# A change to a kernel

A Trainium2 kernel in Tile for eight cores. Each change is traced through the code before it is run; then its result is given, and at the end why.

## The inputs

From the reference program:

~~~python
kernel_name = 'mk_cond_seq_d2_seqx_r4_20015c'
~~~

The reference program's inputs, by name, type and shape, before any split over the cores:

~~~text
x: bfloat16 [8, 512, 288]
cond_1152: bfloat16 [8, 288]
L0_cond_P: bfloat16 [288, 64]
L0_cond_W: bfloat16 [2016, 288]
L0_cond_b: bfloat16 [2016]
L1_cond_w_adaln: bfloat16 [288, 1728]
L1_cond_b_adaln: bfloat16 [1728]
L1_cond_w_qkv: bfloat16 [288, 864]
L1_cond_b_qkv: bfloat16 [864]
L1_cond_w_proj: bfloat16 [288, 288]
L1_cond_b_proj: bfloat16 [288]
L1_cond_w_gate: bfloat16 [288, 4]
L1_cond_w1: bfloat16 [4, 288, 1152]
L1_cond_b1: bfloat16 [4, 1152]
L1_cond_w2: bfloat16 [4, 1152, 288]
L1_cond_b2: bfloat16 [4, 288]
~~~

## The kernel

This version passes the check below. Parts that the changes do not touch are left out, as marked.

~~~python
import numpy as np
from concourse import mybir
import concourse.bass as bass
F = mybir.dt.float32
BF = mybir.dt.bfloat16
H = mybir.dt.float16
I32 = mybir.dt.int32
A = mybir.AluOpType
AF = mybir.ActivationFunctionType
AX = mybir.AxisListType
PSUM = bass.MemoryType.PSUM
C8 = ("core_a", "core_b", "hbm")
NEWTON = 5
PRE = 3
# ... lines 15 to 29 left out
def kernel(tc, ins, outs):
    nc = tc.nc
    V, S, T, G, SY = nc.vector, nc.scalar, nc.tensor, nc.gpsimd, nc.sync
# ... lines 33 to 36 left out
    mm = T.matmul
    x_in, cond_in = ins["x"], ins["cond_1152"]
    vdram = nc.dram_tensor("vflat", [8, 252], F, kind="Internal")
    with tc.tile_pool(name="res", bufs=1) as res, tc.tile_pool(name="wk", bufs=2) as wk:
# ... lines 41 to 43 left out
        S.dma_start(out=cond_sb[:], in_=cond_in[:, :])
# ... lines 45 to 47 left out
        S.dma_start(out=W_sb[:], in_=ins["L0_cond_W"][:, :].rearrange("(t p) c -> p t c", p=126))
# ... lines 49 to 111 left out
        on = res.tile([128, 4, 288], H, name="on")
# ... lines 113 to 117 left out
        gmsa = res.tile([128, 288], F, name="gmsa")
        gmlp = res.tile([128, 288], F, name="gmlp")
# ... lines 120 to 164 left out
        with tc.tile_pool(name="p1", bufs=2) as p1, \
             tc.tile_pool(name="ps1", bufs=1, space=PSUM) as ps1:
# ... lines 167 to 170 left out
            def at(t, fn):
                plan.append((t, seq[0], fn))
                seq[0] += 1
# ... lines 174 to 182 left out
            def v_b():
                wt_ps = ps1.tile([96, 3, 256], BF, name="wt_ps", tag="mi")
# ... lines 185 to 189 left out
                S.copy(WT[:], wt_ps[:, :, 0:252])
                sct_ps = ps1.tile([96, 3, 8], H, name="sct_ps", tag="mi2")
# ... lines 192 to 196 left out
            def v_c():
                v_ps = ps1.tile([8, 252], F, name="v_ps", tag="mi")
# ... lines 199 to 202 left out
                S.copy(vs[:], v_ps[:])
# ... lines 204 to 222 left out
            at(10.5, p_early)
            at(11.0, v_a)
            at(11.2, v_b)
            at(14.0, v_c)
            at(15.9, v_d)
            at(38.0, p_late)
            def n_gram():
                g_ps = ps1.tile([64, 64], F, name="g_ps", tag="ch")
# ... lines 231 to 241 left out
            def n_pt():
                pt_ps = ps1.tile([64, 288], BF, name="pt_ps", tag="mi2")
                for c in range(3):
                    T.transpose(out=pt_ps[:, 96 * c:96 * c + 96], in_=P_sb[:, c, :], identity=identb[0:96, 0:96])
                PT = res.tile([64, 288], F, name="PT")
                S.copy(PT[:], pt_ps[:])
                R["PTh"] = p1.tile([64, 64], H, name="PTh", bufs=1)
                G.tensor_copy(R["PTh"][:], PT[:, 0:64])
                R["PT"] = PT
            def n_init():
# ... lines 252 to 254 left out
                gd_ps = ps1.tile([64, 64], F, name="gd_ps", tag="ch")
# ... lines 256 to 261 left out
            def n_h1():
                t_ps = ps1.tile([64, 64], F, name="t_ps", tag="ch")
# ... lines 264 to 266 left out
                m_ps = ps1.tile([64, 64], F, name="m_ps", tag="ch2")
                mm(m_ps[:], lhsT=idf, rhs=idm3, start=True, stop=False)
                R["T"], R["mps"] = T_sb, m_ps
            def n_h2(half=False):
                def f():
                    Cm, m_ps = R["C"], R["mps"]
                    mm(m_ps[:], lhsT=Cm[:], rhs=R["T"][:], start=False, stop=True)
                    x_ps = ps1.tile([64, 64], F, name="x_ps", tag="xp")
                    mm(x_ps[:], lhsT=Cm[:], rhs=R["X"][:], start=True, stop=True)
                    Cn = p1.tile([64, 64], F, name="Cn", tag="Cm", bufs=3)
                    V.tensor_tensor(out=Cn[:], in0=m_ps[:], in1=cmask, op=A.mult)
                    Mn = p1.tile([64, 64], F, name="Mn", tag="Msb", bufs=2)
                    S.copy(Mn[:], m_ps[:])
                    if half:
                        R["Xh"] = p1.tile([64, 64], H, name="Xh", bufs=1)
                        R["Ch"] = p1.tile([64, 64], H, name="Ch", bufs=1)
                        S.copy(R["Xh"][:], x_ps[:])
                        V.tensor_copy(R["Ch"][:], Cn[:])
                    Xn = p1.tile([64, 64], F, name="Xn", tag="X", bufs=3)
                    S.copy(Xn[:], x_ps[:])
                    R["X"], R["C"], R["M"] = Xn, Cn, Mn
                return f
            def w_early_a():
                xt_ps = ps1.tile([64, 64], F, name="waxt", tag="mi2")
                mm(xt_ps[:], lhsT=R["Xh"][:], rhs=R["Ch"][:], start=True, stop=True)
                R["XTh"] = p1.tile([64, 64], H, name="XTh", bufs=1)
                S.copy(R["XTh"][:], xt_ps[:])
            def w_early_b():
                w_ps = ps1.tile([64, 128], F, name="waw", tag="mi2")
                mm(w_ps[:, 0:64], lhsT=R["PTh"][:], rhs=R["XTh"][:], start=True, stop=True)
                mm(w_ps[:, 64:128], lhsT=R["XTh"][:], rhs=R["PTh"][:], start=True, stop=True)
                R["wah"] = p1.tile([64, 128], H, name="waWWh", bufs=1)
                S.copy(R["wah"][:], w_ps[:])
            def n_xt(nm):
                def f():
                    xt_ps = ps1.tile([64, 64], F, name=nm + "xt", tag="xp")
                    mm(xt_ps[:], lhsT=R["X"][:], rhs=R["C"][:], start=True, stop=True)
                    XT = p1.tile([64, 64], F, name=nm + "XT", bufs=1)
                    S.copy(XT[:], xt_ps[:])
                    R[nm] = XT
                return f
            def n_w(nm, full):
                def f():
                    XT, PT = R[nm], R["PT"]
                    w_ps = ps1.tile([64, 128], F, name=nm + "w", tag="xp")
                    mm(w_ps[:, 0:64], lhsT=PT[:, 0:64], rhs=XT[:], start=True, stop=True)
                    mm(w_ps[:, 64:128], lhsT=XT[:], rhs=PT[:, 0:64], start=True, stop=True)
                    WWh = p1.tile([64, 128], H, name=nm + "WWh", bufs=1)
                    S.copy(WWh[:], w_ps[:])
                    R[nm + "h"] = WWh
                    if full:
                        WW = p1.tile([64, 128], F, name="WW", bufs=1)
                        S.copy(WW[:], w_ps[:])
                        R["WW"] = WW
                return f
            at(13.5, n_gram)
            at(14.6, n_pt)
            at(15.3, n_init)
            def x_t(k):
                def f():
                    if k == 0:
                        R["xT"] = p1.tile([96, 3, 512], BF, name="xT", bufs=1)
                    xt = ps1.tile([96, 512], BF, name="xt", tag="mi")
                    for c in range(4):
                        T.transpose(out=xt[:, 128 * c:128 * c + 128], in_=x_sb[:, c, 96 * k:96 * k + 96], identity=identb[:])
                    S.copy(R["xT"][:, k, :], xt[:])
                return f
            HS = 0.95
            t = 16.3
            for it in range(NEWTON - 1):
                if it == 2:
                    at(t - 0.1, w_early_a)
                    at(t + 0.45, w_early_b)
                at(t, n_h1)
                at(t + HS, n_h2(it == 1))
                if it < 3:
                    at(t + HS + 0.05, x_t(it))
                t += 2 * HS
            def n_check():
                d_ = p1.tile([64, 64], F, name="mchk", bufs=1)
                G.tensor_tensor(out=d_[:], in0=R["M"][:], in1=idm3, op=A.subtract)
                G.tensor_tensor(out=d_[:], in0=d_[:], in1=idf, op=A.subtract)
                G.tensor_tensor(out=d_[:], in0=d_[:], in1=d_[:], op=A.mult)
                R["mchk"] = d_
            def n_check2():
                mx_ = p1.tile([64, 1], F, name="mchx", bufs=1)
                V.tensor_reduce(out=mx_[:], in_=R["mchk"][:], axis=AX.X, op=A.add)
# ... lines 354 to 360 stand in the diff
                state["n"] = state.get("n", 0) + 1
                tag = "sw" if state["n"] % 2 else ("ex" if key == "wah" else "xp")
                s_ps = ps1.tile([64, 128], F, name="s_ps", tag=tag)
                if key == "WW":
                    mm(s_ps[:], lhsT=idf, rhs=R["WW"][:], start=True, stop=False)
                else:
                    mm(s_ps[:], lhsT=identh[0:64, 0:64], rhs=R[key][:], start=True, stop=False)
                state["s_ps"] = s_ps
            def sweep(key, lowout, last=False, ahead=None):
                def f():
                    if not state:
                        src = R[key]
                    else:
                        if "s_ps" not in state:
                            start_w(key)
                        s_ps = state.pop("s_ps")
                        Ln, Un = state["L"], state["U"]
                        mm(s_ps[:, 0:64], lhsT=Ln[:], rhs=Un[:], start=False, stop=False)
                        mm(s_ps[:, 64:128], lhsT=Un[:], rhs=Ln[:], start=False, stop=True)
                        if ahead:
                            start_w(ahead)
                        src = s_ps
                    v_ = p1.tile([64, 1], F, name="v_", tag="v_", bufs=3)
                    jk = p1.tile([64, 64], F, name="junk2", tag="junk")
                    V.tensor_tensor_reduce(out=jk[:], in0=src[:, 0:64], in1=idf, op0=A.mult, op1=A.add,
                                           scale=0.5, scalar=-0.5, accum_out=v_[:])
                    state["vp"], state["v"] = state.get("v"), v_
                    if last:
                        return
                    dt = H if lowout else F
                    Un = p1.tile([64, 64], dt, name="Un", tag="Un" + str(lowout))
                    V.tensor_tensor(out=Un[:], in0=src[:, 0:64], in1=mU, op=A.mult)
                    hp = p1.tile([64, 1], F, name="hp", tag="hp")
                    V.tensor_scalar(out=hp[:], in0=v_[:], scalar1=-0.5, scalar2=v_[:, 0:1], op0=A.is_ge, op1=A.add)
                    rr = p1.tile([64, 1], F, name="rr", tag="rr")
                    V.reciprocal(rr[:], hp[:])
                    Ln = p1.tile([64, 64], dt, name="Ln", tag="Ln" + str(lowout))
# ... lines 398 to 407 stand in the diff
                ts += SWEEP
            for i in range(N32):
                at(ts, sweep("WW", False, last=(i == N32 - 1), ahead="WW" if i < N32 - 1 else None))
                ts += SWEEP + 0.6
            t_s = ts
            def e_a():
                Au = R["Au"]
                Am = p1.tile([64, 64], F, name="Am", bufs=1)
                stt(Am[:], Au[:], 0.5 / (1 << SQ), mU, op1=A.mult)
                G.tensor_copy(w1_sb[0:1, 0, :, 0:1], Au[0:1, 1:5].rearrange("p (e o) -> p e o", o=1))
                G.tensor_copy(w1r[:, 0, 0:1], zcol[:])
                G.tensor_copy(w2_sb[0:1, 0:36:9, 0:1], Au[0:1, 1:5].rearrange("p (e o) -> p e o", o=1))
                for e in range(4):
                    SY.dma_start(out=w1_sb[:, :, e, :], in_=ins["L1_cond_w1"][e, 0:256].rearrange("(k p) n -> p k n", p=128))
                for r in range(3):
                    SY.dma_start(out=w1r[32 * r:32 * r + 32, :, :], in_=ins["L1_cond_w1"][:, 256:288, :].rearrange("e p n -> p e n"))
                for e in range(4):
                    SY.dma_start(out=w2_sb[:, 9 * e:9 * e + 9, :], in_=ins["L1_cond_w2"][e].rearrange("(m p) n -> p m n", p=128))
                at_ps = ps1.tile([64, 64], F, name="at_ps", tag="ex")
                T.transpose(out=at_ps[:], in_=Am[:], identity=idf)
                B = p1.tile([64, 64], F, name="B", bufs=1)
                nB = p1.tile([64, 64], F, name="nB", bufs=1)
                V.tensor_tensor(out=B[:], in0=Am[:], in1=at_ps[:], op=A.subtract)
                V.tensor_tensor(out=nB[:], in0=at_ps[:], in1=Am[:], op=A.subtract)
                R["B"], R["nB"] = B, nB
            def e_b():
                B, nB = R["B"], R["nB"]
                B2 = p1.tile([64, 64], F, name="B2", bufs=1)
                e_ps = ps1.tile([64, 128], F, name="e_ps0", tag="ex")
                mm(e_ps[:, 0:64], lhsT=nB[:], rhs=B[:], start=True, stop=True)
                S.copy(B2[:], e_ps[:, 0:64])
                R["B2"] = B2
            def e_c():
                B, B2 = R["B"], R["B2"]
                e_ps = ps1.tile([64, 128], F, name="e_ps1", tag="ex")
                mm(e_ps[:, 0:64], lhsT=B2[:], rhs=B[:], start=True, stop=True)
                mm(e_ps[:, 64:128], lhsT=B2[:], rhs=B2[:], start=True, stop=True)
                B34 = p1.tile([64, 128], F, name="B34", bufs=1)
                S.copy(B34[:], e_ps[:])
                q1 = p1.tile([64, 64], F, name="q1", bufs=1)
                e0 = p1.tile([64, 64], F, name="e0", bufs=1)
                o0 = p1.tile([64, 64], F, name="o0", bufs=1)
                LL = p1.tile([64, 128], F, name="LL", bufs=1)
                B3 = B34[:, 0:64]
                B2q = p1.tile([64, 64], F, name="B2q", bufs=1)
                B2e = p1.tile([64, 64], F, name="B2e", bufs=1)
                B3o = p1.tile([64, 64], F, name="B3o", bufs=1)
                S.activation(B2q[:], B2[:], AF.Copy, scale=1.0 / 720)
                S.activation(B2e[:], B2[:], AF.Copy, scale=0.5)
                S.activation(B3o[:], B3, AF.Copy, scale=1.0 / 6)
                G.tensor_tensor(out=q1[:], in0=B2q[:], in1=id24, op=A.add)
                G.tensor_tensor(out=e0[:], in0=B2e[:], in1=idf, op=A.add)
                G.tensor_tensor(out=o0[:], in0=B3o[:], in1=B[:], op=A.add)
                G.tensor_tensor(out=LL[:, 0:64], in0=e0[:], in1=o0[:], op=A.add)
                G.tensor_tensor(out=LL[:, 64:128], in0=e0[:], in1=o0[:], op=A.subtract)
                R["B34"], R["q1"], R["LL"] = B34, q1, LL
            def e_d1():
                B, B34, q1 = R["B"], R["B34"], R["q1"]
                B3, B4 = B34[:, 0:64], B34[:, 64:128]
                qe = p1.tile([64, 64], F, name="qe", bufs=1)
                qo = p1.tile([64, 64], F, name="qo", bufs=1)
                QQ = p1.tile([64, 128], F, name="QQ", bufs=1)
                stt(qo[:], B3, 120.0 / 5040, B[:])
                stt(qe[:], B4, 1.0 / 40320, q1[:])
                stt(QQ[:, 0:64], qo[:], 1.0 / 120, qe[:])
                stt(QQ[:, 64:128], qo[:], -1.0 / 120, qe[:])
                R["QQ"] = QQ
            def e_d2():
                e_ps = ps1.tile([64, 128], F, name="e_ps2", tag="ex")
                mm(e_ps[:], lhsT=R["B34"][:, 64:128], rhs=R["QQ"][:], start=True, stop=True)
                RR = p1.tile([64, 128], F, name="RR", tag="RR")
                V.tensor_tensor(out=RR[:], in0=e_ps[:], in1=R["LL"][:], op=A.add)
                R["RR"] = RR
            def e_q(last):
                def f():
                    RR = R["RR"]
                    e_ps = ps1.tile([64, 128], F, name="e_ps3", tag="ex")
                    if not last:
                        mm(e_ps[:, 0:64], lhsT=RR[:, 64:128], rhs=RR[:, 0:64], start=True, stop=True)
                    mm(e_ps[:, 64:128], lhsT=RR[:, 0:64], rhs=RR[:, 64:128], start=True, stop=True)
                    if last:
                        FT = res.tile([64, 64], F, name="FT")
                        V.tensor_tensor(out=FT[:], in0=e_ps[:, 64:128], in1=idf, op=A.subtract)
                        R["FT"] = FT
                    else:
                        RRn = p1.tile([64, 128], F, name="RRn", tag="RR")
# ... lines 494 to 505 stand in the diff
            def a_so():
                sO = p1.tile([96, 3], H, name="sO", bufs=1)
                S.activation(sO[:].unsqueeze(2), R["scT"][:, :, bass.ds(pid, 1)], AF.Copy, scale=0.5)
                sOb = p1.tile([96, 3, 128], H, name="sOb", bufs=1)
                S.copy(sOb[:], sO[:].unsqueeze(2).to_broadcast([96, 3, 128]))
                R["sO"], R["sOb"] = sO, sOb
            def a_bt():
                bc_ps = ps1.tile([128, 8], BF, name="bc_ps", tag="mi2")
                T.transpose(out=bc_ps[:, 0:4], in_=bq_r[:].rearrange("g j d -> g (j d)"), identity=identb[0:4, 0:4])
                T.transpose(out=bc_ps[:, 4:8], in_=bk_r[:].rearrange("g j d -> g (j d)"), identity=identb[0:4, 0:4])
                S.activation(bcol[:, 0:4], bc_ps[:, 0:4], AF.Copy, scale=hd)
                S.copy(bcol[:, 4:8], bc_ps[:, 4:8])
            def a_b1():
                b1_ps = ps1.tile([128, 36], BF, name="b1_ps", tag="mi2")
                T.transpose(out=b1_ps[:], in_=b1_r[:], identity=identb[0:36, 0:36])
                S.copy(b1c[:], b1_ps[:])
            def a_bv():
                bv_ps = ps1.tile([96, 4], F, name="bv_ps", tag="mi2")
                for k in range(3):
                    mm(bv_ps[:, k:k + 1], lhsT=bv_1[0:1, 96 * k:96 * k + 96], rhs=ones1[0:1, 0:1], start=True, stop=True)
                bvT = p1.tile([96, 3], H, name="bvT", bufs=1)
                S.copy(bvT[:], bv_ps[:, 0:3])
                R["bvT"] = bvT
            def a_bv2():
                bw_ps = ps1.tile([1, 288], F, name="bw_ps", tag="sw")
                for k in range(3):
                    mm(bw_ps[:], lhsT=R["bvT"][:, k:k + 1], rhs=wproj[:, k, :], start=(k == 0), stop=False)
                mm(bw_ps[:], lhsT=ones1[0:1, 0:1], rhs=bp_1[:], start=False, stop=True)
                R["bw"] = p1.tile([1, 288], F, name="bw", bufs=1)
                S.copy(R["bw"][:], bw_ps[:])
            def a_mc(vi, m):
                def f():
                    if "mc" not in R:
                        R["mc"] = ps1.tile([128, 12], F, name="mc_ps", tag="mc")
                    v6 = (0, 1, 3, 4)[vi]
                    ci = 3 * vi + m
                    outs_ = []
                    if vi < 2:
                        outs_ = [(0, 96, 288 * v6 + 96 * m)]
                    elif m < 2:
                        outs_ = [(0, 128, 288 * v6 + 128 * m)]
                    else:
                        outs_ = [(32 * r, 32, 288 * v6 + 256) for r in range(3)]
                    for p0, n, col in outs_:
                        for k in range(3):
                            mm(R["mc"][p0:p0 + n, ci:ci + 1], lhsT=wada[:, k, col:col + n], rhs=R["sO"][:, k:k + 1],
                               start=(k == 0), stop=False)
                        mm(R["mc"][p0:p0 + n, ci:ci + 1], lhsT=bada_1[0:1, col:col + n], rhs=ones1[0:1, 0:1],
                           start=False, stop=True)
                return f
            def mods(stage):
                mc = R.get("mc")
                if stage == 0:
                    for vi in range(2):
                        for m in range(3):
                            a_mc(vi, m)()
                    mc = R["mc"]
                    S.copy(modc[0:96, 0:3], mc[0:96, 0:3])
                    S.activation(modc[0:96, 3:6], mc[0:96, 3:6], AF.Identity, bias=ones_f[0:96, 0:1])
                else:
                    del R["mc"]
                    for vi in range(2, 4):
                        for m in range(3):
                            a_mc(vi, m)()
                    mc = R["mc"]
                    S.copy(modc[:, 6:8], mc[:, 6:8])
                    S.copy(modc[0:96, 8:9], mc[0:96, 8:9])
                    S.activation(modc[:, 9:11], mc[:, 9:11], AF.Identity, bias=ones_f[:, 0:1])
                    S.activation(modc[0:96, 11:12], mc[0:96, 11:12], AF.Identity, bias=ones_f[0:96, 0:1])
            def a_g(v6, gt, k):
                def f():
                    if k == 0:
                        R["gp"] = ps1.tile([128, 288], F, name="gp", tag="mc")
                    gp = R["gp"]
                    if k < 3:
                        mm(gp[:], lhsT=R["sOb"][:, k, :], rhs=wada[:, k, 288 * v6:288 * v6 + 288], start=(k == 0), stop=False)
                    else:
                        mm(gp[:], lhsT=ones1[0:1, :], rhs=bada_1[0:1, 288 * v6:288 * v6 + 288], start=False, stop=True)
                        S.copy(gt[:], gp[:])
# ... lines 585 to 596 stand in the diff
                        R["yps"] = ps1.tile([64, 512], F, name="y_ps", tag="ch")
                    mm(R["yps"][:], lhsT=P_sb[:, k, :], rhs=R["xT"][:, k, :], start=(k == 0), stop=(k == 2))
                    if k == 2:
                        R["Y0"] = res.tile([64, 512], H, name="Y0")
                        S.copy(R["Y0"][:], R["yps"][:])
                return f
            def x_z():
                X5b = p1.tile([64, 64], H, name="X5b", bufs=1)
                S.copy(X5b[:], R["wb"][:])
                z_ps = ps1.tile([64, 512], F, name="z_ps", tag="mi2")
                mm(z_ps[:], lhsT=X5b[:], rhs=R["Y0"][:], start=True, stop=True)
# ... lines 608 to 623 stand in the diff
                    mm(r_ps[:], lhsT=identb[:], rhs=x_sb[:, c, :], start=True, stop=False)
# ... lines 625 to 638 stand in the diff
                V.tensor_scalar(out=FV[:], in0=fv_ps[:], scalar1=sg[:, 0:1], scalar2=None, op0=A.mult)
                for c in range(4):
                    mm(R["rps"][c][:], lhsT=R["zT"][:, 128 * c:128 * c + 128], rhs=FV[:], start=False, stop=True)
                    S.copy(x_rot[:, c, :], R["rps"][c][:])
                a_bv2()
                layernorm1(p1, ps1, ("xp", "ex"), mods)
                a_wpb()
                n_check2()
                dv = p1.tile([64, 2], F, name="dv", bufs=1)
                V.tensor_tensor(out=dv[:, 0:1], in0=state["v"][:], in1=state["vp"][:], op=A.subtract)
                V.tensor_scalar(out=dv[:, 1:2], in0=state["v"][:], scalar1=0.5, scalar2=None, op0=A.add)
                V.tensor_tensor(out=dv[:], in0=dv[:], in1=dv[:], op=A.mult)
                V.tensor_scalar(out=dv[:, 0:1], in0=dv[:, 0:1], scalar1=9.0, scalar2=1e-13, op0=A.mult, op1=A.add)
                V.tensor_tensor(out=okq[:, 1:2], in0=dv[:, 1:2], in1=dv[:, 0:1], op=A.is_gt)
            def a_wp():
                for k in range(3):
# ... lines 655 to 662 stand in the diff
                for _, _, fn in sorted(plan, key=lambda p: (p[0], p[1])):
                    fn()
        fr_pool.__exit__(None, None, None)
        def exact_rotation(pf, psf):
            big = 1e15
            Wm = pf.tile([64, 128], F, name="Wm")
            Uf = pf.tile([64, 64], F, name="Uf")
            Lf = pf.tile([64, 64], F, name="Lf")
            tm = pf.tile([64, 64], F, name="tm")
            vf = pf.tile([64, 1], F, name="vf")
            hf = pf.tile([64, 1], F, name="hf")
            rf = pf.tile([64, 1], F, name="rf")
            def clamp(out, in_):
                V.tensor_scalar(out=out, in0=in_, scalar1=big, scalar2=-big, op0=A.min, op1=A.max)
            def sweeps(shift):
                V.memset(Uf[:], 0.0)
                V.memset(Lf[:], 0.0)
                with tc.For_i(0, 66, 1):
                    s_ps = psf.tile([64, 128], F, name="sf")
                    mm(s_ps[:], lhsT=idf, rhs=Wm[:], start=True, stop=False)
                    mm(s_ps[:, 0:64], lhsT=Lf[:], rhs=Uf[:], start=False, stop=False)
                    mm(s_ps[:, 64:128], lhsT=Uf[:], rhs=Lf[:], start=False, stop=True)
                    V.tensor_tensor_reduce(out=tm[:], in0=s_ps[:, 0:64], in1=idf, op0=A.mult, op1=A.add,
                                           scale=0.5, scalar=(-0.5 if shift else 0.0), accum_out=vf[:])
                    if shift:
                        V.tensor_scalar(out=hf[:], in0=vf[:], scalar1=-0.5, scalar2=vf[:, 0:1], op0=A.is_ge, op1=A.add)
                    else:
                        V.tensor_copy(hf[:], vf[:])
                    V.reciprocal(rf[:], hf[:])
                    clamp(rf[:], rf[:])
                    clamp(Uf[:], s_ps[:, 0:64])
                    V.tensor_tensor(out=Uf[:], in0=Uf[:], in1=mU, op=A.mult)
                    V.tensor_scalar(out=Lf[:], in0=s_ps[:, 64:128], scalar1=rf[:, 0:1], scalar2=None, op0=A.mult)
                    clamp(Lf[:], Lf[:])
                    V.tensor_tensor(out=Lf[:], in0=Lf[:], in1=mL, op=A.mult)
            V.tensor_copy(Wm[:, 0:64], R["G"][:])
            V.tensor_copy(Wm[:, 64:128], R["G"][:])
            sweeps(False)
            dsf = pf.tile([64, 1], F, name="dsf")
            V.tensor_scalar(out=dsf[:], in0=vf[:], scalar1=2.0, scalar2=None, op0=A.mult)
            G.tensor_tensor(out=dsf[:], in0=dsf[:], in1=nhalf[0:64, 0:1], op=A.pow)
            def product(lhsT, rhs, out):
                q_ps = psf.tile([64, 64], F, name="qf", bufs=2)
                mm(q_ps[:], lhsT=lhsT, rhs=rhs, start=True, stop=True)
                V.tensor_copy(out, q_ps[:])
            Y = pf.tile([64, 64], F, name="Yf")
            V.tensor_tensor(out=Y[:], in0=Lf[:], in1=idf, op=A.add)
            K, KT = Lf, pf.tile([64, 64], F, name="KT0")
            product(Lf[:], idf, KT[:])
            for n in range(5):
                K2 = pf.tile([64, 64], F, name=f"K{n}")
                KT2 = pf.tile([64, 64], F, name=f"KT{n + 1}")
                product(KT[:], K[:], K2[:])
                product(K[:], KT[:], KT2[:])
                K, KT = K2, KT2
                t_ps = psf.tile([64, 64], F, name="qf", bufs=2)
                mm(t_ps[:], lhsT=KT[:], rhs=Y[:], start=True, stop=True)
                V.tensor_tensor(out=Y[:], in0=t_ps[:], in1=Y[:], op=A.add)
            Xf = pf.tile([64, 64], F, name="Xf")
            XT = pf.tile([64, 64], F, name="XTf")
            product(Y[:], idf, Xf[:])
            V.tensor_scalar(out=Xf[:], in0=Xf[:], scalar1=dsf[:, 0:1], scalar2=None, op0=A.mult)
            product(Xf[:], idf, XT[:])
            product(R["PT"][:, 0:64], XT[:], Wm[:, 0:64])
            product(XT[:], R["PT"][:, 0:64], Wm[:, 64:128])
            sweeps(True)
            sg = pf.tile([64, 1], F, name="sgf")
            V.tensor_scalar(out=sg[:], in0=vf[:], scalar1=-0.5, scalar2=-2.0, op0=A.is_ge, op1=A.mult)
            V.tensor_scalar(out=sg[:], in0=sg[:], scalar1=1.0, scalar2=None, op0=A.add)
            XTh = pf.tile([64, 64], H, name="XTh")
            V.tensor_copy(XTh[:], XT[:])
            z_ps = psf.tile([64, 512], F, name="zf")
            mm(z_ps[:], lhsT=XTh[:], rhs=R["Y0"][:], start=True, stop=True)
            zT = pf.tile([64, 512], H, name="zTf")
            V.tensor_copy(zT[:], z_ps[:])
            u_ps = psf.tile([64, 288], F, name="uf")
            mm(u_ps[:], lhsT=XT[:], rhs=R["PT"][:], start=True, stop=True)
            UT = pf.tile([64, 288], H, name="UTf")
            V.tensor_copy(UT[:], u_ps[:])
            FTs = pf.tile([64, 64], H, name="FTsf")
            V.tensor_scalar(out=FTs[:], in0=R["FT"][:], scalar1=sg[:, 0:1], scalar2=None, op0=A.mult)
            fv_ps = psf.tile([64, 288], F, name="uf")
            mm(fv_ps[:], lhsT=FTs[:], rhs=UT[:], start=True, stop=True)
# ... lines 746 to 758 left out
        def q_proj(g, h, psp, tag, bufs, on_act=False):
# ... lines 760 to 878 left out
        def moe(h, psp, units, hooks={}):
# ... lines 880 to 892 left out
            def w2(e, c):
# ... lines 894 to 901 left out
                if e == 2:
                    V.tensor_tensor(out=a_, in0=a_, in1=gmlp[:], op=A.mult)
                    V.tensor_tensor(out=a_, in0=a_, in1=x1[:, cc_, :], op=A.add)
                if e == 3:
                    V.scalar_tensor_tensor(out=last[c][:], in0=ep, scalar=cw[:, cc_, 3:4], in1=gmlp[:], op0=A.mult, op1=A.mult)
# ... lines 907 to 914 left out
        with tc.tile_pool(name="ps3", bufs=1, space=PSUM) as ps3, tc.tile_pool(name="p3", bufs=1) as p3, \
# ... lines 916 to 997 left out
        with tc.tile_pool(name="ps5", bufs=1, space=PSUM) as ps5, tc.tile_pool(name="p5", bufs=1) as p5, \
# ... lines 999 to 1014 left out
        with tc.tile_pool(name="ps6", bufs=1, space=PSUM) as ps6:
# ... lines 1016 to 1019 left out
        with tc.If(bad > 0):
            with tc.tile_pool(name="pf", bufs=1) as pf:
                with tc.tile_pool(name="psf", bufs=1, space=PSUM) as psf:
                    exact_rotation(pf, psf)
                with tc.tile_pool(name="psg", bufs=1, space=PSUM) as psg:
# ... lines 1025 to 1065 left out
                with tc.tile_pool(name="psh", bufs=1, space=PSUM) as psh:
# ... lines 1067 to 1079 left out
~~~

## The check

Each version is built for the chip and then run in the instruction-level simulator with its race detector on. The run must end, and the outputs must be finite and agree with the reference within bounds. A version can fail by a data race, a semaphore race, a deadlock, NaN or inf, wrong values, a read of memory that it has not written, or a refusal by the build. The simulator fills memory that was never written with NaN and refuses most reads of bytes that still belong to an earlier tile. Tile gives a tile its slot at its first write; tiles of one tag take their slots in the order in which the code first writes them, while other ready work may be reordered; a deadlock over slots is found when the kernel is built.

## Change 1, to the kernel above

~~~diff
--- before.py
+++ after.py
@@ -354,7 +354,7 @@
                 V.tensor_scalar(out=okq[:, 0:1], in0=mx_[:], scalar1=3e-5, scalar2=None, op0=A.is_le)
             at(t + 0.6, n_check)
             at(t, n_xt("wb"))
-            at(t + 0.7, n_w("wb", True))
+            at(24.2, n_w("wb", True))
             t_w = 25.9
             state = {}
             def start_w(key):
@@ -398,10 +398,9 @@
                     V.scalar_tensor_tensor(out=Ln[:], in0=src[:, 64:128], scalar=rr[:, 0:1], in1=mL, op0=A.mult, op1=A.mult)
                     state["L"], state["U"] = Ln, Un
                 return f
-            ts = 21.1
             for i in range(PRE):
-                at(ts, sweep("wah", True, ahead="wah" if 0 < i < PRE - 1 else None))
-                ts += 1.6
+                at((21.1, 22.98, 24.3)[i], sweep("wah", True, ahead="wah" if 0 < i < PRE - 1 else None))
+            ts = 25.9
             ts = max(ts, t_w)
             for i in range(N16):
                 at(ts, sweep("wbh", i < N16 - 1, ahead="wbh" if i < N16 - 1 else "WW"))
@@ -494,12 +493,12 @@
                         S.copy(RRn[:], e_ps[:])
                         R["RR"] = RRn
                 return f
-            at(24.4, e_a)
-            at(25.0, e_b)
-            at(26.0, e_c)
-            at(27.55, e_d1)
-            at(29.15, e_d2)
-            te = 29.9
+            at(22.96, e_a)
+            at(24.25, e_b)
+            at(24.4, e_c)
+            at(25.95, e_d1)
+            at(27.52, e_d2)
+            te = 29.12
             for q in range(SQ):
                 at(te, e_q(q == SQ - 1))
                 te += SWEEP
@@ -585,12 +584,12 @@
                 return f
             at(14.9, a_so)
             tg = 0.0
-            for v6, gt, ts_ in ((2, gmsa, (17.0, 18.9, 20.8, 21.5)), (5, gmlp, (22.5, 25.6, 27.0, 28.6))):
+            for v6, gt, ts_ in ((2, gmsa, (17.0, 18.9, 20.8, 21.5)), (5, gmlp, (24.45, 29.16, 32.36, 35.56))):
                 for k in range(4):
                     at(ts_[k], a_g(v6, gt, k))
-            at(24.6, a_bt)
-            at(25.5, a_b1)
-            at(26.2, a_bv)
+            at(24.42, a_bt)
+            at(25.99, a_b1)
+            at(29.2, a_bv)
             def x_y(k):
                 def f():
                     if k == 0:
@@ -608,16 +607,19 @@
                 zT = p1.tile([64, 512], H, name="zT", bufs=1)
                 S.copy(zT[:], z_ps[:])
                 R["zT"] = zT
-            def x_u():
-                ut_ps = ps1.tile([64, 288], F, name="ut_ps", tag="mi2")
-                mm(ut_ps[:], lhsT=R["wb"][:], rhs=R["PT"][:], start=True, stop=True)
-                UT = p1.tile([64, 288], H, name="UT", bufs=1)
-                S.copy(UT[:], ut_ps[:])
-                R["UT"] = UT
+            def x_u(hh):
+                def f():
+                    if hh == 0:
+                        R["UT"] = p1.tile([64, 288], H, name="UT", bufs=1)
+                    ut_ps = ps1.tile([64, 144], F, name="ut_ps", tag="ch2")
+                    mm(ut_ps[:], lhsT=R["wb"][:], rhs=R["PT"][:, 144 * hh:144 * hh + 144], start=True, stop=True)
+                    S.copy(R["UT"][:, 144 * hh:144 * hh + 144], ut_ps[:])
+                return f
             for k in range(3):
-                at((26.9, 28.5, 30.1)[k], x_y(k))
-            at(31.7, x_z)
-            at(33.3, x_u)
+                at((27.54, 30.76, 33.96)[k], x_y(k))
+            at(37.2, x_z)
+            at(25.96, x_u(0))
+            at(27.6, x_u(1))
             def x_pre(c):
                 def f():
                     r_ps = ps1.tile([128, 288], F, name="r_ps", tag=("ch", "ch2", "mi", "mi2")[c])
@@ -625,14 +627,14 @@
                     R.setdefault("rps", []).append(r_ps)
                 return f
             def x_rotate():
+                for c in range(1, 4):
+                    x_pre(c)()
                 sg0 = p1.tile([64, 1], F, name="sg0", bufs=1)
                 sg = p1.tile([64, 1], F, name="sg", bufs=1)
                 V.tensor_scalar(out=sg0[:], in0=state["v"][:], scalar1=-0.5, scalar2=-2.0, op0=A.is_ge, op1=A.mult)
                 FTs = p1.tile([64, 64], H, name="FTs", bufs=1)
                 stt(FTs[:], R["FT"][:], sg0[:, 0:1], R["FT"][:])
                 V.tensor_scalar(out=sg[:], in0=sg0[:], scalar1=1.0, scalar2=None, op0=A.add)
-                x_pre(2)()
-                x_pre(3)()
                 fv_ps = ps1.tile([64, 288], F, name="fv_ps", tag="sw")
                 mm(fv_ps[:], lhsT=FTs[:], rhs=R["UT"][:], start=True, stop=True)
                 FV = p1.tile([64, 288], H, name="FV", bufs=1)
@@ -655,8 +657,7 @@
                     G.tensor_tensor(out=wpg[:, k, :], in0=wproj[:, k, :], in1=gmsa[0:96, :], op=A.mult)
             def a_wpb():
                 G.tensor_tensor(out=bpg[:], in0=R["bw"][:], in1=gmsa[0:1, :], op=A.mult)
-            at(34.9, x_pre(0))
-            at(36.5, x_pre(1))
+            at(37.3, x_pre(0))
             at(max(t_s, te) + 0.2, x_rotate)
             at(37.0, a_wp)
             with tc.manual_schedule(engines={ET.PE, ET.Activation, ET.DVE, ET.Pool}):
~~~

### Trace

1. The diff, in order.
 - a) `n_w("wb", True)` moves from t + 0.7 to 24.2. It touches tag xp and the tiles wbWWh and WW.
 - b) The PRE sweeps move from 21.1, 22.7, 24.3 to `(21.1, 22.98, 24.3)`, and `ts = 25.9` is set after them. Tags sw and ex.
 - c) e_a to e_d2 and `te` move earlier: 22.96, 24.25, 24.4, 25.95, 27.52, 29.12. Tag ex.
 - d) `a_g` for gmlp moves to (24.45, 29.16, 32.36, 35.56) on tag mc; a_bt, a_b1 and a_bv move on tag mi2.
 - e) x_u splits into two halves of 144 columns, and its tag goes from mi2 to ch2.
 - f) x_y, x_z and x_u get new times: ch for x_y, mi2 for x_z, ch2 for x_u.
 - g) x_rotate calls `x_pre` for c = 1, 2, 3 at its start; only `x_pre(0)` stays in the plan, at 37.3.

2. The order that governs. The closures run by `sorted(plan, key=lambda p: (p[0], p[1]))`, inside `tc.manual_schedule` over PE, Activation, DVE and Pool. The name and the engine list indicate that these four queues keep the order in which the closures are traced. `ps1` has bufs=1, so every tag (mi, mi2, ch, ch2, xp, sw, ex, mc) has one slot. A tile can take its slot only when all accesses of the tag's previous tile are done.

3. Hunk a: the Newton times. t runs 16.3, 18.2, 20.1, 22.0 and ends at 23.9; n_h2 falls at 17.25, 19.15, 21.05, 22.95. n_xt("wb") at 23.9 writes wbxt on xp and evacuates it with `S.copy(XT[:], xt_ps[:])`. Then n_w at 24.2 takes xp. R["wb"] exists by then, and R["PT"] is from 14.6. R["wbh"] is set at 24.2, before the N16 sweep at 25.9. The w_ps copies end inside n_w. This place closes.

4. Hunk b by hand, PRE = 3. The first sweep at 21.1 has an empty `state`, so src = R["wah"], made by w_early_b at 20.55; it leaves L, U and v. Its `ahead` is None, since 0 < 0 is false.
 The second sweep at 22.98 finds no "s_ps", so it calls start_w("wah"): n becomes 1, odd, tag sw. `ahead` is "wah", because 0 < 1 < 2. After the two matmuls into the sw tile, start_w("wah") runs again: n becomes 2, even, and `("ex" if key == "wah" else "xp")` gives ex. Its matmul, `start=True, stop=False`, first writes that ex tile. The tile stays in `state["s_ps"]`.
 The third sweep at 24.3 pops it, adds `lhsT=Ln, rhs=Un` and `lhsT=Un, rhs=Ln` into it, and the DVE reads it for v_, Un and Ln. So this ex tile lives from 22.98 until the DVE reads of the sweep at 24.3.
 `ts` is then 25.9, the value the old loop reached (21.1 + 3 × 1.6), so later sweeps keep their times.

5. Hunk c against that lifetime. Does any e_ closure first write an ex tile between 22.98 and 24.3? e_a at 22.96 precedes the second sweep: at_ps on ex is written by the transpose and read by the two DVE subtractions B and nB in the same closure. The start_w at 22.98 then waits for those reads, which are earlier on the DVE. That part closes.
 e_b is at 24.25, which is above 22.98 and below 24.3. It has `e_ps = ps1.tile([64, 128], F, name="e_ps0", tag="ex")` and `mm(e_ps[:, 0:64], lhsT=nB[:], rhs=B[:], start=True, stop=True)`. At that point the slot ex is held by the half-accumulated s_ps of step 4.

6. Can the e_b matmul get the slot another way? It needs s_ps released. Release needs the DVE reads at 24.3 (`V.tensor_tensor_reduce` on `src[:, 0:64]`, Un, Ln). Those need the two PE matmuls of the sweep at 24.3. Both lie behind the e_b matmul in PE order. So PE waits at e_b for DVE, and DVE waits for PE work queued after e_b. That is a closed cycle.
 Might reordering open it? The tag's first writes are in code order, s_ps then e_ps0; moving only the later sweep's matmuls ahead would break the cycle, but the manual schedule names PE and DVE. Might the other tile of that sweep be on ex instead? No: n = 1 gives sw and n = 2 gives ex, and nothing else calls start_w before 22.98. In the kernel before the change, e_a was at 24.4 and e_b at 25.0, both after 24.3, so the overlap is new.

7. The rest of c. e_c at 24.4 through e_d2 at 27.52 each write and evacuate an ex tile within the closure or before the next ex user. Later start_w keys are "wbh" and "WW", so their even tiles go to xp. Only e_b collides. Where R["Au"] is set lies in lines left out.

8. Hunk d. gmlp's gp on mc starts at 24.45; gmsa's gp was copied at 21.5. It ends with `S.copy(gt[:], gp[:])` at 35.56. a_bt at 24.42, a_b1 at 25.99 and a_bv at 29.2 each copy out their mi2 tile at once. Closed.

9. Hunks e and f. x_u(0) at 25.96 uses ch2, last held by m_ps up to n_h2 at 22.95. Two matmuls of 144 fp32 columns, 576 bytes, fit one bank. UT is fp16 in SBUF, both halves written (0:144, 144:288) by ScalarE before x_rotate reads it. R["xT"] slices come at 17.3, 19.2 and 21.1, before x_y at 27.54. y_ps on ch is copied at 33.96, before x_pre(0) at 37.3. x_z at 37.2 follows R["Y0"].

10. Hunk g. `R["rps"]` is appended in the order 0, then 1, 2, 3, matching `R["rps"][c]`, provided x_rotate comes after 37.3; N16, N32 and SWEEP stand in lines left out. Tags ch2, mi and mi2 are free by their earlier copies.

11. Weighing. Everything but e_b's time closes on the printed lines, apart from what steps 7 and 10 leave to lines left out. e_b at 24.25 asks for the single ex slot while the look-ahead sweep tile holds it until 24.3, and the matmuls that its consumer needs are behind e_b on the same in-order engine. That cycle does not depend on timing, and a slot deadlock shows when the kernel is built, before any value is computed. The forecast is a deadlock.

Verdict before the run: it deadlocks (chance of passing: 5 in 100).

### Result

The version deadlocked.

~~~text
concourse.bass_interp.DeadlockException: Deadlock detected!
Tile e_ps0_421 (needed by I-422, InstMatmult from kernel.py::436) is waiting for a slot of tag 'ex' of pool 'ps1' (bufs=1); all of that tag's slots are held by s_ps_396.
If the tiles on a line above must be live at the same time, raise bufs= for their tag or give some of them another tag.
Core 0, ins I-423, InstTensorCopy from kernel.py::437 deadlocked waiting for instruction I-422, InstMatmult from kernel.py::436 to complete in instruction I-423
Core 0, ins I-424, InstMatmult from kernel.py::378 deadlocked waiting for instruction I-422, InstMatmult from kernel.py::436 to start in instruction I-424
Core 0, ins I-425, InstMatmult from kernel.py::379 deadlocked waiting for instruction I-424, InstMatmult from kernel.py::378 to start in instruction I-425
Core 0, ins I-428, InstCustomDveAnt from kernel.py::385 deadlocked waiting for instruction I-425, InstMatmult from kernel.py::379 to complete in instruction I-428
Core 0, ins I-428, InstCustomDveAnt from kernel.py::385 deadlocked waiting for instruction I-424, InstMatmult from kernel.py::378 to complete in instruction I-428
Core 0, ins I-430, InstTensorTensor from kernel.py::392 deadlocked waiting for instruction I-425, InstMatmult from kernel.py::379 to complete in instruction I-430
Core 0, ins I-430, InstTensorTensor from kernel.py::392 deadlocked waiting for instruction I-428, InstCustomDveAnt from kernel.py::385 to start in instruction I-430
Core 0, ins I-432, InstTensorScalarPtr from kernel.py::394 deadlocked waiting for instruction I-428, InstCustomDveAnt from kernel.py::385 to complete in instruction I-432
Core 0, ins I-432, InstTensorScalarPtr from kernel.py::394 deadlocked waiting for instruction I-430, InstTensorTensor from kernel.py::392 to start in instruction I-432
Core 0, ins I-434, InstReciprocal from kernel.py::396 deadlocked waiting for instructi
~~~

## Trying a fix

Steps 5 and 6 found it: e_ps0_421 is the tile of e_b at 24.25, and s_ps_396 is the look-ahead tile on ex. I-424 and I-425 are its finishing matmuls, I-428 its DVE reader. The repair must place e_b outside 22.98 to 24.3, still after e_a and before e_c.

~~~diff
--- before.py
+++ after.py
@@ -495,5 +495,5 @@
                 return f
             at(22.96, e_a)
-            at(24.25, e_b)
+            at(24.35, e_b)
             at(24.4, e_c)
             at(25.95, e_d1)
~~~

At 24.35 the matmuls and DVE reads of the third sweep are already queued, so ex is released without anything behind e_b. B2 still exists before e_c at 24.4, and no other printed ex tile falls between. The new order adds no tile and no space. The remaining risk is that x_rotate must come after 37.3, which rests on N16, N32 and SWEEP, and that p_late at 38.0 is left out. Both seem likely to hold. Chance of passing: 88 in 100.

The patched version passed the check.

The pass confirms that the patch cures the fault: e_b now follows the sweep at 24.3 in the plan. It gives up e_b's place ahead of that sweep. By the printed order 22.97 would also free the slot, since e_b would then come before the look-ahead tile is opened; that time was not run. "The repair must place e_b outside" is too strong, since the message also offers another tag. I-428 is not the sole "DVE reader"; Un and Ln read the tile too. The forecast guessed at N16, N32, SWEEP and p_late. The patched version was not run on a chip.

## Why change 1 failed

A tag with bufs=1 gives its slot to the next tile only when the accesses of the previous tile are done. If those accesses stand behind the next tile's first write on the same in-order queue, the slot never frees. One slot per tag is in the code, and the wait is in the message. Before the change, e_a at 24.4 and e_b at 25.0 came after the sweep at 24.3, so the look-ahead tile could use ex safely.

On a chip. The build stops while the instructions are being ordered, so no program exists and nothing reaches a chip.

The trace in hindsight. The forecast was right, and steps 4 to 6 decided it. One detail of step 7 is false, without effect on the verdict: e_d1 opens no PSUM tile, so of e_c to e_d2 only e_c and e_d2 write and evacuate an ex tile. Step 2 inferred from the names that the manual schedule keeps trace order on PE and DVE; the message's waits for an instruction "to start" on those queues agree with it. Step 7 left R["Au"] and step 10 left N16, N32 and SWEEP to lines left out. The pass of the patched version, which keeps every moved time except that of e_b, settles those doubts for this check.

To carry over. When a change moves closures in a hand-ordered plan over tags with one slot, list for each tag the tiles that stay open from one closure to a later one, look-ahead accumulators above all, and check that no other first write of that tag now stands ahead of the open tile's remaining accesses on an in-order queue that they depend on. With more slots, the same holds once the open tiles fill them all.
